# A change to a kernel

A Trainium2 kernel in raw Bass. Each change is traced through the code before it is run; then its result is given, and at the end why.

## The inputs

From the reference program:

~~~python
kernel_name = 'mk_conv_seq_d1_conv_nchw16_r2_d6abf6'
~~~

The reference program's inputs, by name, type and shape:

~~~text
x: float32 [8, 16, 56, 56]
L0_conv_f_ana: float32 [9, 1, 9, 9]
L0_conv_f_syn: float32 [1, 9, 9, 9]
L0_conv_ln1g: float32 [2, 160]
L0_conv_ln1b: float32 [2, 160]
L0_conv_qkvw: float32 [2, 160, 480]
L0_conv_qkvb: float32 [2, 480]
L0_conv_projw: float32 [2, 160, 160]
L0_conv_projb: float32 [2, 160]
L0_conv_rpb: float32 [2, 169, 5]
L0_conv_ln2g: float32 [2, 160]
L0_conv_ln2b: float32 [2, 160]
L0_conv_w1: float32 [2, 160, 640]
L0_conv_b1: float32 [2, 640]
L0_conv_w2: float32 [2, 640, 160]
L0_conv_b2: float32 [2, 160]
L0_conv_linw: float32 [160, 144]
L0_conv_linb: float32 [144]
L0_conv_convw: float32 [16, 160, 1, 1]
L0_conv_convb: float32 [16]
~~~

## The kernel

This version passes the check below. Parts that the changes do not touch are left out, as marked.

~~~python
from contextlib import ExitStack
import concourse.bass as bass
from concourse import mybir
F32 = mybir.dt.float32
F32R = mybir.dt.float32r
ALU = mybir.AluOpType
ACT = mybir.ActivationFunctionType
AX = mybir.AxisListType
B, C, H, W = 8, 16, 56, 56
K, FS, WIN = 9, 9, 7
DIM = K * C + C
HEADS, HD = 5, 32
# ... lines 13 to 18 left out
TT = 2 * W
# ... lines 20 to 22 left out
SN = SR * W
SPI = H // SR
NS = B * SPI
HALF = [(0, 4), (4, 3)]
WT = WIN * WIN
WP = 64
QP = WP + WT
GK = 2 * WT
NG = W // (2 * WIN)
# ... lines 32 to 37 left out
WQ = WT + 1
QN = 16 * WQ
FT = MLP // 128
# ... lines 41 to 51 left out
RB, XW = 4, 32
NB4 = H // RB
XO = W // 2
NP = RB * XO
TB = K * XO
TA = 2 * RB + FS - 2
CJ = 3
# ... lines 59 to 62 left out
def view(t, p0, n, off, dims):
    row = t.shape[-1]
    return bass.AP(tensor=t, offset=p0 * row + off, ap=[[row, n]] + [list(d) for d in dims])
def dram(t, off, dims):
    return bass.AP(tensor=t, offset=off, ap=[list(d) for d in dims])
def reach(engine, sem, value):
    if isinstance(value, int) and value <= 0:
        return
    engine.wait_ge(sem, value)
# ... lines 72 to 76 left out
    def slot(self, use):
        return self.at[use] % self.banks
# ... lines 79 to 82 left out
        return sum(self.weight[m] for m in range(n % self.banks, n, self.banks))
# ... lines 84 to 96 left out
        self.total = [seen.get(s, 0) for s in range(3)]
    def slot(self, use):
        return self.of[use]
    def filled(self, use):
        return self.nth[use]
def split_passes(nc, out, hi, lo, rest, w_hi, w_lo, w_rest, act_moves):
    pairs = [(hi, w_hi), (lo, w_hi), (hi, w_lo), (rest, w_rest)]
    for n, (a, w) in enumerate(pairs):
        lhs, rhs = (w, a) if act_moves else (a, w)
        last = nc.tensor.matmul(out, lhs, rhs, start=(n == 0), stop=(n == len(pairs) - 1))
    return last
# ... lines 108 to 114 left out
        keep = Persistent(nc, ctx)
# ... lines 116 to 141 left out
class Handed:
    def __init__(self, nc, ctx, xs0, ys, f_syn):
# ... lines 144 to 149 left out
        self.xa = self.strips.enter_context(nc.sbuf_tensor("xa", [TT, ST * DIM], F32))
        self.s_xa = self.strips.enter_context(nc.semaphore("xa_in"))
# ... lines 152 to 176 left out
def phase_a(nc, keep, late, x, f_ana, ln1g, ln1b, qkvw, qkvb, projw, projb, rel, relT, ln2g, ln2b, w1, b1, w2, b2,
            linwT, linb, convwT, convb, wmask, xs0):
    with ExitStack() as ctx:
# ... lines 180 to 235 left out
        BIAS = [("qkv", 0, 0, 0), ("w1", 0, 1, 0), ("w1", 0, 1, 512), ("qkv", 1, 0, 0), ("w1", 1, 1, 0), ("w1", 1, 1, 512)]
# ... lines 237 to 528 left out
            def turn(g, q):
                h, bank = q // 2, turn_ps[q % 2]
                reach(pe, s_win, g + 1)
                reach(pe, s_plo, 4 * g + q - 1)
                for w in range(4):
                    off = (4 * (q % 2) + w) * PR * PR + ROW0[h] * PR
                    last = nc.tensor.transpose(bank[0:PART[h], w * 128:(w + 1) * 128], win[:, off:off + PART[h]], keep.ident[:])
                last.then_inc(s_turn, 1)
# ... lines 537 to 611 left out
def phase_b(nc, keep, late, xs0, xs1, ys):
    with ExitStack() as ctx:
# ... lines 614 to 623 left out
        xa, xr = late.xa, sb("xr", [TT, ST * DIM])
        x1, x1b = sb("x1", [TT, ST * DIM]), sb("x1b", [TT, ST * DIM])
        xo, yz = sb("xo", [TT, ST * DIM]), sb("yz", [TT, ST * DIM])
        z1, z2 = sb("z1", [TT, ST * ZW]), sb("z2", [TT, ST * ZW])
        st = [sb(f"st{n}", [TT, ST * 6]) for n in range(2)]
        mean = [sb(f"mean{n}", [TT, ST]) for n in range(2)]
        rs = [sb(f"rs{n}", [TT, ST]) for n in range(2)]
        half, mhalf, by_dim, eps = sb("half", [TT, ST]), sb("mhalf", [TT, ST]), sb("by_dim", [TT, ST]), sb("eps", [TT, ST])
        one = sb("one", [TT, 1])
        ln_tmp = [[sb(f"ln_tmp{n}_{k}", [TT, ST]) for k in range(8)] for n in range(2)]
        std = sb("std", [TT, ST])
        z1t = [sb("z1t_hi", [128, ZN], F32R), sb("z1t_lo", [128, ZN], F32R), sb("z1t_rest", [CK, ZN], F32R)]
# ... lines 636 to 639 left out
        q4, k4 = sb("q4", [128, QN]), sb("k4", [128, QN])
# ... lines 641 to 649 left out
        ht = sb("ht", [128, FT * SN])
        s_xa, s_xr, s_xo, s_yz, s_dup = late.s_xa, sem("xr_in"), sem("xo_out"), sem("yz_out"), sem("dup")
# ... lines 652 to 654 left out
        rm_full = [sem(f"rm_full{n}") for n in range(3)]
        rm_free = [sem(f"rm_free{n}") for n in range(3)]
        shared = [*rm, pt_ps]
        s_st = [sem("stats1"), sem("stats2")]
        s_rs = [sem("rs1"), sem("rs2")]
        s_pow = sem("pow2")
        s_norm = [sem("norm1"), sem("norm2")]
        s_z = [sem("z1_full"), sem("z2_full")]
        s_hi1, s_hi2, s_oth = sem("z1t_hi_done"), sem("z2t_hi_done"), sem("ot_hi_done")
        s_sfull, s_sadd, s_smax, s_ssub = sem("s_full"), sem("s_add"), sem("s_max"), sem("s_sub")
# ... lines 665 to 683 stand in the diff
        def ring_a(i):
            if isinstance(i, int) and i < 0:
                return PRO
            return END if isinstance(i, int) and i == 2 * NS - 1 else RA
        def bank_a(i, use):
            return ra[ring_a(i).slot(use)]
        def a_full(i, use):
            ring = ring_a(i)
            s = ring.slot(use)
            before = 0 if ring is PRO else PRO.fills(s) + i * RA.fills(s)
            return ra_full[s], before + ring.filled(use)
        def a_room(i, use):
            ring = ring_a(i)
            s = ring.slot(use)
            before = 0 if ring is PRO else PRO.frees(s) + i * RA.frees(s)
            return ra_free[s], before + ring.freed_before(use)
        def a_freed(i, use, readers=None):
# ... lines 701 to 735 stand in the diff
        block = ctx.enter_context(nc.Block())
        def bodies(engine, body):
# ... lines 738 to 750 left out
        def _(sp):
# ... lines 752 to 772 left out
            def repeat_margins(b0, nb):
                img, row = HP * HP * DIM, HP * DIM
                for b in range(b0, b0 + nb):
                    sp.dma_start(dram(xs1, b * img + W * DIM, [[row, H], [1, SHIFT * DIM]]),
                                 dram(xs1, b * img, [[row, H], [1, SHIFT * DIM]])).then_inc(s_dup, 16)
                    sp.dma_start(dram(xs1, b * img + H * row, [[row, SHIFT], [1, W * DIM]]),
                                 dram(xs1, b * img, [[row, SHIFT], [1, W * DIM]])).then_inc(s_dup, 16)
                    sp.dma_start(dram(xs1, b * img + H * row + W * DIM, [[row, SHIFT], [1, SHIFT * DIM]]),
                                 dram(xs1, b * img, [[row, SHIFT], [1, SHIFT * DIM]])).then_inc(s_dup, 16)
            def body(i, la, lm, ahead=None):
                if ahead is not None:
# ... lines 784 to 790 stand in the diff
                    nxt = 1 if (isinstance(i, int) and i == NS - 1) or la == 1 else 0
                    load(xr, s_xr, i + 1, nxt)
            load(xr, s_xr, 0, 0)
            late.store_pair(sp, B // 2 - 1, late.tok, late.s_store)
            sp.wait_ge(s_norm[0], 1)
# ... lines 796 to 823 left out
        def _(pool):
# ... lines 825 to 842 left out
            def repeat_rest(t, s, t0=0, nt=ST):
                once = view(t, 0, TT, t0 * ZW + 128, [[ZW, nt], [0, 2], [1, REST]])
                gp.tensor_tensor(view(t, 0, TT, t0 * ZW + DIM, [[ZW, nt], [REST, 2], [1, REST]]), once,
                                 view(one, 0, TT, 0, [[0, nt], [0, 2], [0, REST]]), ALU.mult).then_inc(s, 1)
# ... lines 847 to 864 left out
            def body(i, la, lm, ln):
# ... lines 866 to 868 left out
                if ln is not None:
                    pool.wait_ge(s_norm[0], i + 2)
                    repeat_rest(z1, s_z[0])
                if lm is None and la is None:
                    gp.memset(vb[:], 1.0)
                    for t in pr:
                        gp.memset(t[:], 0.0)
# ... lines 876 to 890 stand in the diff
        @block.scalar
        def _(act):
            act_ = nc.scalar.activation
            def body(i, la, lm, ln):
                m = i - 1
                def front_hi(hf):
                    t0, nt = HALF[hf]
                    for part, dst, rows in (("A", z1t[0], 128), ("C", z1t[2], CR)):
                        use = f"T1{part}{hf}"
                        act.wait_ge(*a_full(i, use))
                        act_(view(dst, 0, rows, t0 * WIN, [[WIN, nt], [WP, 16], [1, WIN]]),
                             view(bank_a(i, use), 0, rows, 0, [[TT, nt], [WIN, 16], [1, WIN]]), ACT.Copy).then_inc(s_hi1, 1)
                def queries(hf):
                    use = f"Q{hf}"
                    act.wait_ge(*a_full(i, use))
                    for odd in range(2):
                        last = act_(qm[:, odd * QN + hf * QH:odd * QN + (hf + 1) * QH], bank_a(i, use)[:, 0:QH], ACT.Copy,
                                    scale=keep.qpair[:, odd:odd + 1])
                    last.then_inc(a_freed(i, use)[0], 1)
                def keys(hf):
# ... lines 911 to 1013 stand in the diff
            v = nc.vector
            def stats(n, x_, i, tiles=range(ST), last=True):
                for t in tiles:
                    ins = v.bn_stats(st[n][:, t * 6:(t + 1) * 6], x_[:, t * DIM:(t + 1) * DIM])
                if last:
                    ins.then_inc(s_st[n], 1)
            def variance(i, hf):
# ... lines 1021 to 1034 left out
            def normalise(n, z, x_, t0, nt):
                for t in range(t0, t0 + nt):
                    ins = v.tensor_scalar(z[:, t * ZW:t * ZW + DIM], x_[:, t * DIM:(t + 1) * DIM],
                                          mean[n][:, t:t + 1], rs[n][:, t:t + 1], ALU.subtract, ALU.mult)
                ins.then_inc(s_norm[n], 1)
# ... lines 1040 to 1049 left out
            def body(i, la, lm, ln):
# ... lines 1051 to 1074 left out
                def scores_less_max(j, n_):
                    n = n_ * NG + j + 1
                    dve.wait_ge(s_sadd, n)
# ... lines 1078 to 1080 left out
                    reach(dve, s_exp, n - 2)
                    v.tensor_tensor(sm[j % 2][:].rearrange("q (g k) -> q g k", k=WT), s3,
                                    view(mx, 0, QP, 0, [[1, 2 * HEADS], [0, WT]]), ALU.subtract).then_inc(s_ssub, 1)
# ... lines 1084 to 1089 stand in the diff
                    v.tensor_tensor(view(os_, 0, QP, 0, [[ZW, 2], [HD, 4], [1, HD]]),
                                    view(so, 0, QP, OC, [[512, 2], [VW, 4], [1, HD]]),
                                    view(rd, 0, QP, 0, [[HEADS, 2], [1, 4], [0, HD]]), ALU.mult)
                    v.tensor_tensor(view(os_, 0, QP, 128, [[ZW, 2], [HD, 3], [1, HD]]),
                                    view(so, 0, QP, OC + 4 * VW, [[512, 2], [0, 3], [1, HD]]),
                                    view(rd, 0, QP, 4, [[HEADS, 2], [0, 3], [0, HD]]), ALU.mult).then_inc(s_od, 1)
                def linear_out(n):
                    use = f"L{n}"
# ... lines 1098 to 1230 stand in the diff
            mm, tr = nc.tensor.matmul, nc.tensor.transpose
            def turn(z, hf, bank_of, room, full, name):
                t0, nt = HALF[hf]
                for part, f0, rows in (("A", 0, 128), ("C", 128, CR)):
                    use = f"{name}{part}{hf}"
                    reach(pe, *room(use))
                    for t in range(nt):
                        c = (t0 + t) * ZW + f0
                        last = tr(bank_of(use)[0:rows, t * TT:(t + 1) * TT], z[:, c:c + rows], keep.ident[0:TT, 0:TT])
                    last.then_inc(full(use), 1)
            def body(i, la, lm, ln):
                m = i - 1
                def room_a(use):
                    reach(pe, *a_room(i, use))
                def filled_a(use, last):
                    last.then_inc(a_full(i, use)[0], 1)
# ... lines 1247 to 1250 left out
                def front_turned(hf):
                    if hf == 0:
                        pe.wait_ge(s_z[0], i + 2)
                    turn(z1, hf, lambda u: bank_a(i, u), lambda u: a_room(i, u), lambda u: a_full(i, u)[0], "T1")
                def front_product(name, hf):
                    c0, n = {"Q": (0, 128), "K": (128, 128), "B": (256, 2 * HD)}[name]
                    use = f"{name}{hf}"
                    if use == "Q0":
                        pe.wait_ge(*a_freed(i, "T1C1"))
                    room_a(use)
# ... lines 1261 to 1280 stand in the diff
                            c0 = row * SX + b * WT
                            h, p = SLOT.index(c0 // GK), c0 // WT % 2
                            rows = slice(row * WP, (row + 1) * WP)
                            for w in range(2):
                                c = j // 2 * QH + w * (4 * WQ) + (2 * (j % 2) + p) * WQ
                                q = qm[rows, h % 2 * QN + c:h % 2 * QN + c + WT] if h < 4 else q4[rows, c:c + WT]
                                k = (kt if h < 4 else k4)[rows, c:c + WT]
# ... lines 1288 to 1306 stand in the diff
                        for p in range(2):
                            for w in range(2):
                                last = mm(so[w * WP:w * WP + WT, p * 512 + OC + h * VW:p * 512 + OC + (h + 1) * VW],
                                          pt[p * WP:p * WP + WT, h * GK + w * WT:h * GK + (w + 1) * WT],
                                          vb[p * WP:p * WP + WT, j * VJ + (w * HEADS + h) * VW:j * VJ + (w * HEADS + h + 1) * VW],
# ... lines 1312 to 1331 stand in the diff
                def mlp_out(n):
                    use = f"W{n}"
                    t0, nt = PAIRS[n]
# ... lines 1335 to 1350 left out
                def linear(ns):
                    for n in ns:
                        use = f"L{n}"
                        t0, nt = LPAIRS[n]
                        room_m(use)
                        for t in range(nt):
                            c = slice((t0 + t) * TT, (t0 + t + 1) * TT)
                            o = bank_m(i, 1, use)[0:TT, t * DIM:(t + 1) * DIM]
# ... lines 1359 to 1456 stand in the diff
        def sb(name, shape, dt=F32):
            return ctx.enter_context(nc.sbuf_tensor(name, shape, dt))
        def sem(name):
            return ctx.enter_context(nc.semaphore(name))
        G, J = 2, CJ
        KC = K * C
        NC = NB4 * C
        YB = NB4 + 2
# ... lines 1465 to 1669 left out
    src = {k.replace("L0_conv_", ""): np.asarray(v) for k, v in inputs.items()}
    def padded_pairs(x):
        rows = np.zeros((B // 2, C, 2, PW, PW), x.dtype)
# ... lines 1673 to 1675 left out
        rows = np.zeros((3 * WIN, PR, K + 1, WIN), f.dtype)
# ... lines 1677 to 1681 left out
        rows = np.zeros((2, TA, XW, K, XO), f.dtype)
# ... lines 1683 to 1718 left out
~~~

## The check

Each version is built for the chip and then run in the instruction-level simulator with its race detector on. The run must end, and the outputs must be finite and agree with the reference within bounds. A version can fail by a data race, a semaphore race, a deadlock, NaN or inf, wrong values, a read of memory that it has not written, or a refusal by the build. The simulator fills memory that was never written with NaN and refuses most reads of bytes that still belong to an earlier tile.

## Change 1, to the kernel above

~~~diff
--- before.py
+++ after.py
@@ -665,19 +665,18 @@
         s_exp, s_ptf, s_pte, s_of, s_rec, s_od = (sem("exp_done"), sem("pt_full"), sem("pt_out"), sem("o_full"),
                                                   sem("o_rec"), sem("o_done"))
         s_x1b, s_std, s_xm = sem("x1b_done"), sem("std_done"), sem("x_mean")
-        FRONT = ["T1A0", "T1C0", "T1A1", "T1C1", "Q0", "K0", "B0", "V0", "Q1", "V1", "K1", "V2", "V3", "B1"]
+        FRONT = ["T1A0", "T1C0", "T1A1", "T1C1", "Q0", "K0", "B0", "V0", "V1", "Q1", "K1", "B1", "V2", "V3", "OT0"]
         PRO = Ring(FRONT, 3, {})
-        RA = Ring(["T1A0", "T1C0", "T1A1", "T1C1", "OT0", "Q0", "K0", "OT1", "B0", "V0", "Q1", "OT2", "V1", "OT3", "K1",
-                   "P0", "P1", "P2", "V2", "V3", "B1", "T2A1", "T2C1"], 3, {})
-        END = Ring(["OT0", "OT1", "OT2", "OT3", "P0", "P1", "P2", "T2A1", "T2C1"], 3, {})
+        RA = Ring(["OT1", "T1A0", "T1C0", "T1A1", "T1C1", "Q0", "K0", "B0", "V0", "V1", "OT2", "OT3", "P0", "P1", "P2",
+                   "Q1", "K1", "B1", "V2", "V3", "OT0", "T2A1", "T2C1"], 3, {})
+        END = Ring(["OT1", "OT2", "OT3", "P0", "P1", "P2", "T2A1", "T2C1"], 3, {})
         PAIRS = [(0, 2), (2, 1), (3, 1), (4, 1), (5, 1), (6, 1)]
         LPAIRS = [(0, 2), (2, 2), (4, 2), (6, 1)]
-        T2 = [("T2A0", 1), ("T2C0", 2)]
-        MLP_USES = [(f"G{g}", g % 3) for g in range(2 * FT)] + [(f"W{n}", (n + 1) % 2) for n in range(len(PAIRS))]
-        LIN_USES = [("L0", 1), ("L1", 0), ("L2", 2), ("L3", 1)]
-        T2_LIN = [("T2A0", 0), ("T2C0", 2)]
-        RM0 = Slots(T2)
-        RM = [Slots(MLP_USES + T2), Slots(MLP_USES + LIN_USES + T2_LIN)]
+        T2_USES = [("T2A0", 1), ("T2C0", 0)]
+        G_USES = [(f"G{g}", n) for g, n in enumerate((2, 1, 0, 2, 1, 0, 1, 2, 0, 1))]
+        L_USES = [("L0", 2), ("L1", 0), ("L2", 1), ("L3", 2)]
+        W_USES = [(f"W{n}", n % 2) for n in range(len(PAIRS))]
+        RM = [Slots(T2_USES + G_USES + W_USES), Slots(T2_USES + G_USES + L_USES + W_USES)]
         RS_STEPS = [5, 3]
         PROJ = [(0, 1), (1, 3), (4, 3)]
         QH = QN // 2
@@ -701,35 +700,31 @@
             ring = ring_a(i)
             s, n = a_room(i, use)
             return s, n + (ring.weight[ring.at[use]] if readers is None else readers)
-        def ring_m(i, lm):
-            return RM0 if lm is None else RM[lm]
         def bank_m(i, lm, use):
-            return shared[ring_m(i, lm).slot(use)]
+            return shared[RM[lm].slot(use)]
         def m_before(i, lm, slot):
-            if lm is None:
-                return 0
-            per = [r.total[slot] for r in (RM0, *RM)]
-            return per[0] + ((i - 1) * per[1] if lm == 0 else NS * per[1] + (i - NS - 1) * per[2])
+            per = [r.total[slot] for r in RM]
+            return (i - 1) * per[0] if lm == 0 else NS * per[0] + (i - NS - 1) * per[1]
         def m_count(i, lm, use):
-            ring = ring_m(i, lm)
+            ring = RM[lm]
             return m_before(i, lm, ring.slot(use)) + ring.filled(use)
         def m_full(i, lm, use):
-            return rm_full[ring_m(i, lm).slot(use)], m_count(i, lm, use)
+            return rm_full[RM[lm].slot(use)], m_count(i, lm, use)
         def m_freed(i, lm, use):
-            return rm_free[ring_m(i, lm).slot(use)], m_count(i, lm, use)
+            return rm_free[RM[lm].slot(use)], m_count(i, lm, use)
         def m_room(i, lm, use):
-            return rm_free[ring_m(i, lm).slot(use)], m_count(i, lm, use) - 1
-        def t2_half_freed(i, lm):
-            return rm_free[2], m_before(i, lm, 2)
+            return rm_free[RM[lm].slot(use)], m_count(i, lm, use) - 1
         def turned_full(i, lm, use):
-            return m_full(i, lm, use) if use[-1] == "0" else a_full(i, use)
+            return m_full(i, lm, use) if use[-1] == "0" else a_full(i - 1, use)
         def turned_bank(i, lm, use):
-            return bank_m(i, lm, use) if use[-1] == "0" else bank_a(i, use)
+            return bank_m(i, lm, use) if use[-1] == "0" else bank_a(i - 1, use)
+        def turned_room(i, lm, use):
+            return m_room(i, lm, use) if use[-1] == "0" else a_room(i - 1, use)
         def turned_freed(i, lm, use):
-            return m_freed(i, lm, use) if use[-1] == "0" else a_freed(i, use)
-        def m_linear_freed(i):
+            return m_freed(i, lm, use) if use[-1] == "0" else a_freed(i - 1, use)
+        def linear_freed(i):
             if isinstance(i, int) and i <= NS + 1:
-                return rm_free[0], 0
+                return rm_free[2], 0
             return m_freed(i - 1, 1, "L3")
         def hi2(i, n):
             return 4 * i + n
@@ -784,7 +779,7 @@
                     sp.wait_ge(s_norm[0], i + 2)
                     load(xa, s_xa, i + 2, ahead)
                 if lm is not None:
-                    sp.wait_ge(*m_freed(i, lm, "W5" if lm == 0 else "L3"))
+                    sp.wait_ge(*m_freed(i, lm, "W5"))
                     store(i - 1, lm)
                 if la is not None and not (isinstance(i, int) and i == 2 * NS - 1):
                     sp.wait_ge(*a_freed(i, "P2"))
@@ -876,15 +871,23 @@
                     gp.tensor_copy(view(gather, 0, QP, 0, [[WT, 2], [1, WT]]),
                                    view(keep.ident, 0, QP, 0, [[WP, 2], [1, WT]]))
                     gp.tensor_copy(gather[:, GK:QP], keep.ident[0:QP, WT:WP]).then_inc(s_clear, 1)
-                if la is not None:
-                    for hf, (t0, nt) in enumerate(HALF):
-                        pool.wait_ge(s_rs[1], RS_STEPS[1] * (2 * i + hf + 1))
-                        gp.tensor_tensor(rs[1][:, t0:t0 + nt], ln_tmp[1][5][:, t0:t0 + nt], mhalf[:, 0:nt], ALU.pow).then_inc(s_pow, 1)
-                        pool.wait_ge(s_norm[1], 2 * i + hf + 1)
-                        repeat_rest(z2, s_z[1], t0, nt)
-                        if la == 1:
-                            pool.wait_ge(*m_freed(i, lm, "W5"))
-                            base_second(i, hf, t0, nt)
+                def power(hf):
+                    t0, nt = HALF[hf]
+                    pool.wait_ge(s_rs[1], RS_STEPS[1] * (2 * i + hf + 1))
+                    gp.tensor_tensor(rs[1][:, t0:t0 + nt], ln_tmp[1][5][:, t0:t0 + nt], mhalf[:, 0:nt], ALU.pow).then_inc(s_pow, 1)
+                def turned_rest(hf):
+                    pool.wait_ge(s_norm[1], 2 * i + hf + 1)
+                    repeat_rest(z2, s_z[1], *HALF[hf])
+                if la is not None:
+                    power(0)
+                    turned_rest(0)
+                    power(1)
+                    if la == 1:
+                        pool.wait_ge(*m_freed(i, lm, "L3" if lm == 1 else "W5"))
+                        base_second(i, 0, *HALF[0])
+                    turned_rest(1)
+                    if la == 1:
+                        base_second(i, 1, *HALF[1])
                 if la == 0:
                     base_first()
             bodies(pool, body)
@@ -911,103 +914,103 @@
                     use = f"K{hf}"
                     act.wait_ge(*a_full(i, use))
                     act_(kt[:, hf * QH:(hf + 1) * QH], bank_a(i, use)[:, 0:QH], ACT.Copy).then_inc(a_freed(i, use)[0], 1)
-                def fifth_head(hf, n, parts=(0, 1)):
+                def fifth_head(hf):
                     use = f"B{hf}"
-                    act.wait_ge(*a_full(n, use))
+                    act.wait_ge(*a_full(i, use))
                     dims = [[2 * WQ, 4], [1, WT]]
-                    for p in parts:
-                        act_(view(q4, p * WP, HD, hf * QH + p * WQ, dims), view(bank_a(n, use), 0, HD, p * WQ, dims), ACT.Copy,
+                    for p in range(2):
+                        act_(view(q4, p * WP, HD, hf * QH + p * WQ, dims), view(bank_a(i, use), 0, HD, p * WQ, dims), ACT.Copy,
                              scale=float(HD) ** -0.5)
-                        last = act_(view(k4, p * WP, HD, hf * QH + p * WQ, dims), view(bank_a(n, use), HD, HD, p * WQ, dims),
+                        last = act_(view(k4, p * WP, HD, hf * QH + p * WQ, dims), view(bank_a(i, use), HD, HD, p * WQ, dims),
                                     ACT.Copy)
-                    if p == 1:
-                        last.then_inc(a_freed(n, use)[0], 1)
+                    last.then_inc(a_freed(i, use)[0], 1)
                 def values(j, n):
                     use = f"V{j}"
                     act.wait_ge(*a_full(n, use))
                     act_(view(vb, 0, QP, j * VJ, [[VW, 2 * HEADS], [1, HD]]),
                          view(bank_a(n, use), 0, QP, 0, [[HD, 2 * HEADS], [1, HD]]), ACT.Copy).then_inc(a_freed(n, use)[0], 1)
-                def exps(j):
-                    act.wait_ge(s_ssub, i * NG + j + 1)
+                def exps(j, n):
+                    act.wait_ge(s_ssub, n * NG + j + 1)
                     act_(view(pr[j % 2], 0, QP, 0, [[WP, 2 * HEADS], [1, WT]]), view(sm[j % 2], 0, QP, 0, [[WT, 2 * HEADS], [1, WT]]),
                          ACT.Exp).then_inc(s_exp, 1)
-                def weights_out(j):
-                    act.wait_ge(s_ptf, i * NG + j + 1)
+                def weights_out(j, n):
+                    act.wait_ge(s_ptf, n * NG + j + 1)
                     act_(pt[:], pt_ps[0:QP, 0:HEADS * GK], ACT.Copy).then_inc(s_pte, 1)
                 def outputs_hi(j):
-                    use = f"OT{j}"
-                    act.wait_ge(*a_full(i, use))
+                    use, n = f"OT{j}", m if j == 0 else i
+                    act.wait_ge(*a_full(n, use))
                     for dst, rows, c0 in ((ot[0], 128, 0), (ot[2], CR, 2 * QP)):
                         for p in range(2):
                             last = act_(view(dst, 0, rows, (2 * j + p) * WIN, [[W, 2], [TT, WIN], [1, WIN]]),
-                                        view(bank_a(i, use), 0, rows, c0 + p * QP, [[WP, 2], [WIN, WIN], [1, WIN]]), ACT.Copy)
+                                        view(bank_a(n, use), 0, rows, c0 + p * QP, [[WP, 2], [WIN, WIN], [1, WIN]]), ACT.Copy)
                     last.then_inc(s_oth, 1)
-                def t_hi(n, hf):
+                def t_hi(hf):
                     t0, nt = HALF[hf]
                     for part, dst, rows in (("A", z2t[0], 128), ("C", z2t[2], CR)):
                         use = f"T2{part}{hf}"
-                        act.wait_ge(*turned_full(n, lm, use))
-                        act_(dst[0:rows, t0 * TT:(t0 + nt) * TT], turned_bank(n, lm, use)[0:rows, 0:nt * TT],
+                        act.wait_ge(*turned_full(i, lm, use))
+                        act_(dst[0:rows, t0 * TT:(t0 + nt) * TT], turned_bank(i, lm, use)[0:rows, 0:nt * TT],
                              ACT.Copy).then_inc(s_hi2, 1)
-                if lm is not None:
-                    for g in range(2 * FT):
-                        hf, f = divmod(g, FT)
-                        t0, nt = HALF[hf]
-                        use = f"G{g}"
-                        act.wait_ge(*m_full(i, lm, use))
-                        act_(ht[:, f * SN + t0 * TT:f * SN + (t0 + nt) * TT], bank_m(i, lm, use)[:, 0:nt * TT],
-                             ACT.Gelu_apprx_tanh).then_inc(m_freed(i, lm, use)[0], 1)
-                        if g == 0 and la is not None:
-                            values(3, i - 1)
-                        if g == 2:
-                            t_hi(m, 1)
-                        if g == 4 and la is not None:
-                            fifth_head(1, i - 1, (0,))
-                    if la is not None:
-                        fifth_head(1, i - 1, (1,))
-                elif la is not None:
-                    values(3, i - 1)
-                    fifth_head(1, i - 1)
-                if la is not None:
-                    exps(0)
-                    exps(1)
+                def gelu(g):
+                    hf, f = divmod(g, FT)
+                    t0, nt = HALF[hf]
+                    use = f"G{g}"
+                    act.wait_ge(*m_full(i, lm, use))
+                    act_(ht[:, f * SN + t0 * TT:f * SN + (t0 + nt) * TT], bank_m(i, lm, use)[:, 0:nt * TT],
+                         ACT.Gelu_apprx_tanh).then_inc(m_freed(i, lm, use)[0], 1)
+                if lm is not None:
+                    t_hi(0)
+                if la is not None:
+                    weights_out(1, i)
+                    exps(2, i)
+                    values(2, m)
+                    values(3, m)
+                if lm is not None:
+                    gelu(0)
+                    gelu(1)
+                    gelu(2)
+                if la is not None:
+                    outputs_hi(0)
+                if lm is not None:
+                    t_hi(1)
+                    gelu(3)
+                    gelu(4)
+                if la is not None:
+                    weights_out(2, i)
+                if lm is not None:
+                    gelu(5)
+                    gelu(6)
+                if la is not None:
+                    outputs_hi(1)
+                if lm is not None:
+                    gelu(7)
+                    gelu(8)
+                    gelu(9)
+                if la is not None:
+                    exps(3, i)
                 if ln is not None:
                     front_hi(0)
-                if la is not None:
-                    weights_out(0)
-                    exps(2)
-                if ln is not None:
                     front_hi(1)
-                if la is not None:
-                    weights_out(1)
-                    outputs_hi(0)
-                if ln is not None:
                     queries(0)
-                if la is not None:
-                    weights_out(2)
-                if ln is not None:
                     keys(0)
-                if la is not None:
-                    outputs_hi(1)
-                    exps(3)
-                if ln is not None:
-                    fifth_head(0, i)
+                    fifth_head(0)
+                if la is not None:
+                    weights_out(3, i)
+                if ln is not None:
                     values(0, i)
-                if la is not None:
-                    weights_out(3)
+                    exps(0, i + 1)
+                    values(1, i)
+                if la is not None:
+                    outputs_hi(2)
+                if ln is not None:
+                    weights_out(0, i + 1)
+                if la is not None:
+                    outputs_hi(3)
                 if ln is not None:
                     queries(1)
-                if la is not None:
-                    outputs_hi(2)
-                if ln is not None:
-                    values(1, i)
-                if la is not None:
-                    outputs_hi(3)
-                if ln is not None:
                     keys(1)
-                    values(2, i)
-                if la is not None:
-                    t_hi(i, 0)
+                    fifth_head(1)
+                    exps(1, i + 1)
             bodies(act, body)
         @block.vector
         def _(dve):
@@ -1084,6 +1087,8 @@
                 def outputs(j):
                     n = i * NG + j + 1
                     dve.wait_ge(s_of, n)
+                    if j < 2 or ln is not None:
+                        dve.wait_ge(s_sfull, n + 2)
                     v.reciprocal(view(rd, 0, QP, 0, [[HEADS, 2], [1, HEADS]]),
                                  view(so, 0, QP, OC + HD, [[512, 2], [VW, HEADS]])).then_inc(s_rec, 1)
                     dve.wait_ge(s_rec, n)
@@ -1098,133 +1103,134 @@
                     t0, nt = LPAIRS[n]
                     dve.wait_ge(*m_full(i, 1, use))
                     if n == 0:
-                        dve.wait_ge(*m_freed(i, 1, "W4"))
-                        dve.wait_ge(*m_freed(i, 1, "W5"))
                         dve.wait_ge(s_std, m - NS + 1)
+                        dve.wait_ge(s_x1b, m + 1)
+                        reach(dve, s_yz, 64 * (m - NS))
                     for t in range(nt):
                         cols = slice((t0 + t) * DIM, (t0 + t + 1) * DIM)
                         ins = v.scalar_tensor_tensor(yz[:, cols], bank_m(i, 1, use)[0:TT, t * DIM:(t + 1) * DIM],
-                                                     std[:, t0 + t:t0 + t + 1], yz[:, cols], ALU.mult, ALU.add)
+                                                     std[:, t0 + t:t0 + t + 1], x1b[:, cols], ALU.mult, ALU.add)
                     ins.then_inc(m_freed(i, 1, use)[0], 1)
                 def outputs_lo(j):
-                    use = f"OT{j}"
+                    use, n = f"OT{j}", m if j == 0 else i
                     dve.wait_ge(s_oth, i * NG + j + 1)
                     for dst, src, p0, rows, c0 in ((ot[1], ot[0], 0, 128, 0), (ot[2], ot[2], REST, REST, 2 * QP)):
                         for p in range(2):
                             o = (2 * j + p) * WIN
                             dims = [[W, 2], [TT, WIN], [1, WIN]]
                             ins = v.tensor_tensor(view(dst, p0, rows, o, dims),
-                                                  view(bank_a(i, use), p0, rows, c0 + p * QP, [[WP, 2], [WIN, WIN], [1, WIN]]),
+                                                  view(bank_a(n, use), p0, rows, c0 + p * QP, [[WP, 2], [WIN, WIN], [1, WIN]]),
                                                   view(src, p0, rows, o, dims).bitcast(F32), ALU.subtract)
-                    ins.then_inc(a_freed(i, use)[0], 1)
-                def t_lo(n, hf):
+                    ins.then_inc(a_freed(n, use)[0], 1)
+                def t_lo(hf):
                     t0, nt = HALF[hf]
                     cols = slice(t0 * TT, (t0 + nt) * TT)
                     for k, (part, dst, src, rows) in enumerate((("A", z2t[1], z2t[0], slice(0, 128)),
                                                                ("C", z2t[2], z2t[2], slice(REST, 2 * REST)))):
                         use = f"T2{part}{hf}"
-                        dve.wait_ge(s_hi2, hi2(n, 2 * hf + k + 1))
-                        v.tensor_tensor(dst[rows, cols], turned_bank(n, lm, use)[rows, 0:nt * TT], src[rows, cols].bitcast(F32),
-                                        ALU.subtract).then_inc(turned_freed(n, lm, use)[0], 1)
+                        dve.wait_ge(s_hi2, hi2(m, 2 * hf + k + 1))
+                        v.tensor_tensor(dst[rows, cols], turned_bank(i, lm, use)[rows, 0:nt * TT], src[rows, cols].bitcast(F32),
+                                        ALU.subtract).then_inc(turned_freed(i, lm, use)[0], 1)
                 def mlp_out(n):
                     use = f"W{n}"
                     t0, nt = PAIRS[n]
                     dve.wait_ge(*m_full(i, lm, use))
                     if n == 0:
-                        dve.wait_ge(s_x1b, m + 1)
                         if lm == 0:
+                            dve.wait_ge(s_x1b, m + 1)
                             reach(dve, s_xo, 32 * m)
                         else:
-                            reach(dve, s_yz, 64 * (m - NS))
+                            for k in range(1, len(LPAIRS)):
+                                dve.wait_ge(*m_freed(i, 1, f"L{k}"))
                     cols = slice(t0 * DIM, (t0 + nt) * DIM)
-                    v.tensor_tensor((xo if lm == 0 else yz)[:, cols], bank_m(i, lm, use)[0:TT, 0:nt * DIM], x1b[:, cols],
-                                    ALU.add).then_inc(m_freed(i, lm, use)[0], 1)
+                    v.tensor_tensor((xo if lm == 0 else yz)[:, cols], bank_m(i, lm, use)[0:TT, 0:nt * DIM],
+                                    (x1b if lm == 0 else yz)[:, cols], ALU.add).then_inc(m_freed(i, lm, use)[0], 1)
+                def residual(n):
+                    use = f"P{n}"
+                    dve.wait_ge(*a_full(i, use))
+                    cols = slice(PROJ[n][0] * DIM, sum(PROJ[n]) * DIM)
+                    v.tensor_tensor(x1[:, cols], bank_a(i, use)[0:TT, 0:PROJ[n][1] * DIM], xr[:, cols],
+                                    ALU.add).then_inc(a_freed(i, use)[0], 1)
+                def x1_stats(n, last):
+                    dve.wait_ge(*a_freed(i, f"P{n}"))
+                    stats(1, x1, i, range(PROJ[n][0], sum(PROJ[n])), last)
+                if la is not None:
+                    scores_biased(2, i, la)
+                    scores_less_max(2, i)
+                if lm is not None:
+                    t_lo(0)
+                    dve.wait_ge(s_pow, 2 * m + 2)
+                    normalise(1, z2, x1, *HALF[1])
                 if lm == 1:
-                    dve.wait_ge(s_pow, 2 * m + 2)
-                    reach(dve, *m_linear_freed(i))
+                    reach(dve, *linear_freed(i))
                     v.reciprocal(std[:], rs[1][:]).then_inc(s_std, 1)
                 if ln is not None:
                     dve.wait_ge(s_xa, 32 * (i + 2))
                     stats(0, xa, i + 1)
+                if la is not None:
+                    outputs(0)
+                if la is not None:
+                    outputs_lo(0)
+                if lm is not None:
+                    t_lo(1)
                 if lm is None and la is None:
                     clear_turned()
                 if la is not None:
-                    scores_biased(0, i, la)
-                if lm is not None:
-                    t_lo(m, 1)
-                if la is not None:
-                    scores_less_max(0, i)
-                    scores_biased(1, i, la)
-                    scores_less_max(1, i)
+                    scores_biased(3, i, la)
+                    scores_less_max(3, i)
+                    outputs(1)
                 if ln is not None:
                     dve.wait_ge(s_rs[0], RS_STEPS[0] * (i + 2))
                     normalise(0, z1, xa, 0, ST)
                 if lm is None and la is None:
                     clear_rest()
+                if la is not None:
+                    outputs_lo(1)
+                if lm == 1:
+                    for n in range(len(LPAIRS)):
+                        linear_out(n)
+                if ln is not None:
+                    front_lo(0)
                 if lm is not None:
                     mlp_out(0)
-                if la is not None:
-                    scores_biased(2, i, la)
-                    scores_less_max(2, i)
-                if ln is not None:
-                    front_lo(0)
+                if ln is not None:
+                    front_lo(1)
                 if lm is not None:
                     mlp_out(1)
-                if la is not None:
-                    outputs(0)
-                if ln is not None:
-                    front_lo(1)
-                if lm == 1:
+                if lm is not None:
                     mlp_out(2)
-                if la is not None:
-                    scores_biased(3, i, la)
-                    outputs_lo(0)
-                    outputs(1)
-                    scores_less_max(3, i)
-                    outputs_lo(1)
+                if ln is not None:
+                    scores_biased(0, i + 1, ln)
+                    scores_less_max(0, i + 1)
+                if la is not None:
                     outputs(2)
+                    outputs_lo(2)
                     outputs(3)
-                    outputs_lo(2)
-                if lm is not None:
-                    mlp_out(2 + lm)
-                if la is not None:
                     outputs_lo(3)
                 if lm is not None:
-                    mlp_out(3 + lm)
+                    mlp_out(3)
+                    mlp_out(4)
                 if la is not None:
                     dve.wait_ge(s_xr, 32 * (i + 1))
                     reach(dve, s_x1b, i)
-                    def residual(n):
-                        use = f"P{n}"
-                        dve.wait_ge(*a_full(i, use))
-                        cols = slice(PROJ[n][0] * DIM, sum(PROJ[n]) * DIM)
-                        v.tensor_tensor(x1[:, cols], bank_a(i, use)[0:TT, 0:PROJ[n][1] * DIM], xr[:, cols],
-                                        ALU.add).then_inc(a_freed(i, use)[0], 1)
-                    def x1_stats(n, last):
-                        dve.wait_ge(*a_freed(i, f"P{n}"))
-                        stats(1, x1, i, range(PROJ[n][0], sum(PROJ[n])), last)
                     residual(0)
                     residual(1)
                     x1_stats(0, False)
                     x1_stats(1, True)
                     variance(i, 0)
                     residual(2)
-                if lm is not None:
-                    mlp_out(4 + lm)
+                if ln is not None:
+                    scores_biased(1, i + 1, ln)
                 if la is not None:
                     dve.wait_ge(s_pow, 2 * i + 1)
                     normalise(1, z2, x1, *HALF[0])
+                if ln is not None:
+                    scores_less_max(1, i + 1)
+                if la is not None:
                     x1_stats(2, True)
-                if lm == 0:
+                    variance(i, 1)
+                if lm is not None:
                     mlp_out(5)
-                if lm == 1:
-                    for n in range(4):
-                        linear_out(n)
-                if la is not None:
-                    variance(i, 1)
-                    t_lo(i, 0)
-                    dve.wait_ge(s_pow, 2 * i + 2)
-                    normalise(1, z2, x1, *HALF[1])
             bodies(dve, body)
         @block.tensor
         def _(pe):
@@ -1261,20 +1267,20 @@
                     filled_a(use, split_passes(nc, bank_a(i, use)[0:n, 0:QH], *[view(t, 0, t.shape[0], hf * 4 * WP, [[8 * WP, 2], [WP, 4], [1, WQ]])
                                                  for t in z1t],
                                                *[w[:, c0:c0 + n] for w in keep.w["qkv", ln]], True))
-                def values(j):
+                def values(j, n, l):
                     use = f"V{j}"
-                    room_a(use)
-                    wv = [w[:, 2 * DIM:3 * DIM] for w in keep.w["qkv", ln]]
+                    reach(pe, *a_room(n, use))
+                    wv = [w[:, 2 * DIM:3 * DIM] for w in keep.w["qkv", l]]
                     for w in range(2):
                         c = slice((8 * w + 2 * j) * WP, (8 * w + 2 * j) * WP + QP + 1)
-                        last = split_passes(nc, bank_a(i, use)[0:QP + 1, w * DIM:(w + 1) * DIM], *[t[:, c] for t in z1t], *wv, False)
-                    filled_a(use, last)
+                        last = split_passes(nc, bank_a(n, use)[0:QP + 1, w * DIM:(w + 1) * DIM], *[t[:, c] for t in z1t], *wv, False)
+                    last.then_inc(a_full(n, use)[0], 1)
                 def scores(j, n):
                     if j % 2 == 0:
                         for name in "QKB":
                             pe.wait_ge(*a_freed(n - 1, f"{name}{j // 2}"))
                     reach(pe, s_sadd, n * NG + j)
-                    reach(pe, s_od, n * NG + {0: 0, 1: 0, 2: 0, 3: 1}[j])
+                    reach(pe, s_od, n * NG + j - 2)
                     pe.nop(nofuse=True)
                     for b in range(HEADS):
                         for row in range(2):
@@ -1288,19 +1294,18 @@
                                 last = mm(so[w * WP:w * WP + WT, row * 512 + b * WT:row * 512 + (b + 1) * WT], q, k,
                                           start=True, stop=True)
                     last.then_inc(s_sfull, 1)
-                def weights_turned(j):
-                    n = i * NG + j
-                    pe.wait_ge(s_exp, n + 1)
-                    reach(pe, s_pte, n)
-                    if j == 0 and lm is not None:
-                        pe.wait_ge(*m_freed(i, lm, "G8"))
+                def weights_turned(j, n):
+                    pe.wait_ge(s_exp, n * NG + j + 1)
+                    reach(pe, s_pte, n * NG + j)
+                    if lm is not None and j > 1:
+                        pe.wait_ge(*m_freed(i, lm, "G3" if j == 2 else "G7" if lm == 0 else "L3"))
                     for h in range(HEADS):
                         last = tr(pt_ps[:, h * GK:h * GK + QP], pr[j % 2][:, SLOT[h] * 2 * WP:(SLOT[h] + 1) * 2 * WP], gather[:])
                     last.then_inc(s_ptf, 1)
                 def outputs(j):
                     pe.wait_ge(s_pte, i * NG + j + 1)
-                    pe.wait_ge(*a_freed(i - 1, f"V{j}"))
-                    pe.wait_ge(s_sadd, i * NG + (3 if j == 0 else 4))
+                    pe.wait_ge(*a_freed(m, f"V{j}"))
+                    pe.wait_ge(s_sadd, i * NG + (j + 2 if ln is not None else min(j + 2, NG)))
                     reach(pe, s_od, i * NG + j)
                     pe.nop(nofuse=True)
                     for h in range(HEADS):
@@ -1312,20 +1317,25 @@
                                           start=True, stop=True)
                     last.then_inc(s_of, 1)
                 def outputs_turned(j):
-                    use = f"OT{j}"
+                    use, n = f"OT{j}", m if j == 0 else i
                     pe.wait_ge(s_od, i * NG + j + 1)
-                    room_a(use)
+                    reach(pe, *a_room(n, use))
                     for f0, rows, c0 in ((0, 128, 0), (128, CR, 2 * QP)):
                         for p in range(2):
-                            last = tr(bank_a(i, use)[0:rows, c0 + p * QP:c0 + (p + 1) * QP],
+                            last = tr(bank_a(n, use)[0:rows, c0 + p * QP:c0 + (p + 1) * QP],
                                       os_[:, p * ZW + f0:p * ZW + f0 + rows], keep.ident[0:QP, 0:QP])
-                    filled_a(use, last)
+                    last.then_inc(a_full(n, use)[0], 1)
                 def mlp_in(gs):
                     for g in gs:
                         use = f"G{g}"
                         hf, f = divmod(g, FT)
                         t0, nt = HALF[hf]
                         room_m(use)
+                        if g % FT == 0:
+                            pe.wait_ge(*turned_freed(i, lm, f"T2A{hf}"))
+                            pe.wait_ge(*turned_freed(i, lm, f"T2C{hf}"))
+                        if la is not None and g in (0, 7):
+                            pe.wait_ge(s_pte, i * NG + (2 if g == 0 else 3))
                         last = split_passes(nc, bank_m(i, lm, use)[:, 0:nt * TT], *[t[:, t0 * TT:(t0 + nt) * TT] for t in z2t],
                                             *[w[:, f * 128:(f + 1) * 128] for w in keep.w["w1", lm]], True)
                         filled_m(use, last)
@@ -1359,98 +1369,87 @@
                             last = split_passes(nc, o, z2t[0][:, c], z2t[1][:, c], z2t[2][0:CR, c],
                                                 keep.lin[0][:], keep.lin[1][:], keep.lin[2][0:CR, :], False)
                         filled_m(use, last)
-                def mlp_turned(n, hf):
-                    turn(z2, hf, lambda u: turned_bank(n, lm, u),
-                         lambda u: m_room(n, lm, u) if hf == 0 else a_room(n, u), lambda u: turned_full(n, lm, u)[0], "T2")
-                if lm is not None:
-                    pe.wait_ge(*t2_half_freed(i, lm))
+                def mlp_turned(hf):
+                    pe.wait_ge(s_z[1], 2 * m + hf + 1)
+                    turn(z2, hf, lambda u: turned_bank(i, lm, u), lambda u: turned_room(i, lm, u),
+                         lambda u: turned_full(i, lm, u)[0], "T2")
+                if la is not None:
+                    outputs(0)
+                    scores(2, i)
+                if lm is not None:
+                    mlp_turned(0)
+                if la is not None:
+                    weights_turned(1, i)
+                    values(2, m, la)
+                    values(3, m, la)
+                if lm is not None:
                     mlp_in(range(3))
-                    pe.wait_ge(s_z[1], 2 * m + 2)
-                    mlp_turned(m, 1)
+                if la is not None:
+                    outputs_turned(0)
+                if lm is not None:
+                    mlp_turned(1)
                     mlp_in(range(3, FT))
                 if la is not None:
-                    scores(1, i)
-                if lm is not None:
-                    pe.wait_ge(*a_freed(m, "T2A1"))
-                    pe.wait_ge(*a_freed(m, "T2C1"))
-                    mlp_in(range(FT, 2 * FT))
+                    outputs(1)
+                    scores(3, i)
+                    weights_turned(2, i)
+                if lm is not None:
+                    mlp_in(range(FT, FT + 2))
+                if la is not None:
+                    outputs_turned(1)
+                if lm is not None:
+                    mlp_in(range(FT + 2, 2 * FT))
+                if lm == 1:
+                    linear(range(len(LPAIRS)))
+                if ln is not None:
+                    front_turned(0)
                 if lm is not None:
                     mlp_out(0)
-                if la is not None:
-                    scores(2, i)
-                if ln is not None:
-                    front_turned(0)
-                if la is not None:
-                    weights_turned(0)
-                if lm is not None:
-                    mlp_out(1)
-                if la is not None:
-                    outputs(0)
                 if ln is not None:
                     front_turned(1)
                 if lm is None and la is None:
                     pe.wait_ge(s_clear, 2)
-                if la is not None:
-                    weights_turned(1)
-                if lm == 1:
+                if lm is not None:
+                    mlp_out(1)
+                if ln is not None:
+                    front_product("Q", 0)
+                    front_product("K", 0)
+                    front_product("B", 0)
+                if lm is not None:
                     mlp_out(2)
                 if la is not None:
-                    outputs_turned(0)
-                    scores(3, i)
-                if ln is not None:
-                    front_product("Q", 0)
-                if la is not None:
-                    outputs(1)
-                    weights_turned(2)
-                if ln is not None:
-                    front_product("K", 0)
-                if la is not None:
-                    outputs_turned(1)
-                if ln is not None:
-                    front_product("B", 0)
-                if la is not None:
                     outputs(2)
                 if ln is not None:
-                    values(0)
-                if la is not None:
-                    weights_turned(3)
-                if ln is not None:
-                    front_product("Q", 1)
+                    scores(0, i + 1)
+                if la is not None:
+                    weights_turned(3, i)
+                if ln is not None:
+                    values(0, i, ln)
+                    values(1, i, ln)
                 if la is not None:
                     outputs_turned(2)
-                if ln is not None:
-                    values(1)
                 if la is not None:
                     outputs(3)
-                if lm is not None:
-                    mlp_out(2 + lm)
+                if ln is not None:
+                    scores(1, i + 1)
+                    weights_turned(0, i + 1)
+                if lm is not None:
+                    mlp_out(3)
                 if la is not None:
                     outputs_turned(3)
                 if lm is not None:
-                    mlp_out(3 + lm)
-                if ln is not None:
-                    front_product("K", 1)
+                    mlp_out(4)
                 if la is not None:
                     pe.wait_ge(*a_freed(i, "OT3"))
                     projection(0)
                     projection(1)
-                if la is not None:
                     projection(2)
-                if lm is not None:
-                    mlp_out(4 + lm)
-                if ln is not None:
-                    values(2)
-                    scores(0, i + 1)
-                if lm == 0:
+                if ln is not None:
+                    front_product("Q", 1)
+                    front_product("K", 1)
+                    front_product("B", 1)
+                if lm is not None:
                     mlp_out(5)
-                if lm == 1:
-                    linear(range(4))
-                if la is not None:
-                    pe.wait_ge(s_z[1], 2 * i + 1)
-                    mlp_turned(i, 0)
-                if ln is not None:
-                    values(3)
-                    front_product("B", 1)
             bodies(pe, body)
 def phase_c(nc, keep, late, out):
     with ExitStack() as ctx:
~~~

### Trace

1. The hunks, in order.
- Tables: new `FRONT`, `RA`, `END` orders for the three `ra` banks. `RM0` goes. T2, G, L and W uses get new slots in `shared = [*rm, pt_ps]`, with slot 2 being `pt_ps`.
- Helpers: the odd T2 half now belongs to ring `i - 1`; `turned_room` and `linear_freed` are new.
- SP: the store always waits for `W5`.
- Pool: `power(1)` now precedes the base work, and the wait before `base_second` becomes `L3` or `W5`.
- ACT: reordered; `exps(0)`, `exps(1)` and `weights_out(0)` for `i + 1` run in body `i`.
- DVE: reordered; a new `s_sfull` wait in `outputs`; `linear_out` reads `x1b`, and `mlp_out` then adds to `yz`.
- PE: reordered; new thresholds on `s_od`, `s_sadd` and `s_pte`.

2. Ring A. `RA` indices are OT1 0, T1A0 1, T1C0 2, T1A1 3, T1C1 4, Q0 5, K0 6, B0 7, V0 8, V1 9, OT2 10, OT3 11, P0..P2 12..14, Q1 15, K1 16, B1 17, V2 18, V3 19, OT0 20, T2A1 21, T2C1 22. PE in body i issues OT1, T1*, Q0, K0, B0, V0, V1, OT2, OT3, P*, Q1, K1, B1. Body i+1 then issues V2, V3, OT0 (with `m`) and the T2 half (with `i - 1`). This is the list order. In body -1 `PRO` gives T1*, Q0, K0, B0, V0, V1, Q1, K1, B1; body 0 adds V2, V3, OT0, and has no T2 because `lm` is None. `END` omits OT0 because step 2*NS-1 has no successor. In body 2*NS, T2A1 resolves through ring 2*NS-1, which is `END`. The orders agree.

3. Ring A rooms, modulo 3. T1A0 (slot 1) follows T2C1, freed by `t_lo(1)`. T1C1 (slot 1) follows T1A0, whose drain by `front_lo(0)` precedes `front_lo(1)`. V0 (2) follows Q0, V1 (0) follows K0, OT2 (1) follows B0, OT3 (2) follows V0, P0 (0) follows V1. Q1, K1, B1 follow P0, P1, P2. DVE runs all three `residual` calls without waiting on Q1, so no cycle arises there.

4. Shared slots. G slots are 2,1,0,2,1,0,1,2,0,1, and T2A0 is in 1, T2C0 in 0. Could G0 overwrite `pt_ps` before it is drained? G0 waits `s_pte` for `i * NG + 2`, which is `weights_out(1)`. G7 waits for `+ 3`, after turn 2. `weights_turned(2)` waits for G3, and `weights_turned(3)` for G7 or, with `lm == 1`, L3. L0 follows G7 and L3 follows L0, so L3 covers the bank. In body 2*NS, with no `la`, the earlier `outputs(3)` already waited `s_pte` for its fourth drain. L1 and L2 are in slots 0 and 1 after G8 and G9; W0 and W1 follow them; the next T2A0 and T2C0 follow W5 and W4. `m_before` starts at zero for i = 1 and needs no `RM0` term.

5. The `so` banks hold both scores and outputs. The Trainium skill's PSUM page says a TensorE write and a VectorE access in one bank and quadrant collide even at different columns. PE order is outputs(0), scores(2), outputs(1), scores(3), outputs(2), scores(0,i+1), outputs(3), scores(1,i+1). scores(2) waits `s_od` only for `i*NG + 0`, so can it write while DVE reads outputs(0)? DVE waits `dve.wait_ge(s_sfull, n + 2)` with n = i*NG+1. That is i*NG+3, exactly the completion of scores(2), so the read begins after it.

6. The same, onward. outputs(1) waits `s_sadd` for i*NG+3 (scores 2 read) and `s_od` for +1. scores(3) needs `s_od` +1. outputs(2) needs `s_sadd` +4 and `s_od` +2. outputs(3) needs `s_sadd` +5 when `ln` exists, covering scores(0,i+1). scores(1,i+1) asks `s_od` for (i+1)*4-1 = i*4+3. In the final attention body `min(j + 2, NG)` caps the wait, and `j < 2 or ln is not None` skips scores that never come. Both sides match.

7. The softmax buffers. `exps(j)` rewrites `pr[j % 2]`. On ACT, `exps(2,i)` follows `weights_out(0,i)` of the previous body, `exps(3)` follows `weights_out(1)`, `exps(0,i+1)` follows `weights_out(2)`, and `exps(1,i+1)` follows `weights_out(3)`. Each waits `s_ptf`, so the PE read has ended. For `pt`, PE turns j+1 only after outputs(j), and the skill's TensorE page has MATMULs completing in program order; `weights_out(j+1)` therefore lands after the last read.

8. Operand halves. Q0/K0/B0 products for i+1 follow scores(0) and (1) of step i; Q1/K1/B1 follow scores(2) and (3). V0 follows outputs(0), V1 outputs(1), and V2/V3 run in the next body after all earlier outputs. V2/V3 still need the old `z1t`; T1A0, which permits `front_hi` to overwrite it, is later on PE. They use `la` in body i, which is the same step's layer.

9. First trip. `exps(0,0)` runs in body -1 over `pr` that Pool zeroes. PE waits `s_clear` for 2 before Q0, and the chain through scores(0,0), `s_sadd`, `s_ssub` reaches ACT, so the memset is ordered first. V0 and V1 reach `vb` through the same wait.

10. Possible cycle at a middle trip. The beginning of body i needs `t_lo(0)` (T2 half 0, with `s_z[1]` at 2m+1 from body m), then `normalise(1, z2, x1, *HALF[1])` after `s_pow` 2m+2. Pool issues `power(1)` before its base work, then `turned_rest(1)` after that normalise; PE's second turn waits 2m+2. Does Pool's `L3` wait hold this up? It names body m's L3, already reachable without the next body; at m = NS it names W5 of the same body, and DVE's tail now stops at `variance(i, 1)`. No cycle.

11. The late part of the trip. DVE does `front_lo(0)`, W0, `front_lo(1)`, W1, W2, scores 0 of i+1, then outputs(2). PE gives T1 half 0, W0, T1 half 1, W1, Q0/K0/B0, W2, outputs(2), scores(0,i+1), turn 3, V0, V1, OT2, outputs(3), scores(1,i+1). ACT reaches `exps(0,i+1)` after `weights_out(3)` and `values(0)`; all producers lie earlier. OT2's drain precedes DVE `outputs(3)`, so `os_` is free, and that call's `s_sfull` target i*4+6 is scores(1,i+1), issued before OT3. W5 follows W3 in slot 1, and DVE reaches `mlp_out(3)` before it.

12. `yz` and `x1b`. `linear_out(0)` waits `s_x1b`, `s_std` and the earlier `s_yz` store, then writes `yz`. W0 reads it after L1, L2, L3; L3 shares slot 2 with L0 and counts past it, so all four writes are covered. Pool overwrites `x1b` after L3 (the last reader when `lm == 1`) or W5 (when `lm == 0`). SP stores after W5, now the final write. The sum is the same three terms in another order.

13. `z2` half 1 is now written in the next body, before `residual(0)` alters `x1`; its earlier readers were drained by `t_lo(1)`. `std` is computed from `rs[1]` before `variance(i, 0)` lets Pool rewrite it. The bodies of `base_first`, `base_second` and `scores_biased` are left out, so nothing is concluded from them.

14. No fault was met. The riskiest new access is DVE's read of outputs in `so` with scores(j+2) already queued on PE; `dve.wait_ge(s_sfull, n + 2)` together with `reach(pe, s_od, n * NG + j - 2)` closes it. The forecast is a pass, with the remaining doubt in the omitted helpers.

Verdict before the run: it passes the check (chance of passing: 77 in 100).

### Result

The version passed the check.

## Why change 1 passed

A near version deadlocked:

~~~text
DeadlockException: Deadlock detected!
simulate(): machine quiescent with 34 timeline(s) still parked — deadlock:
  core 0 I-1792: parked on SemWait { wait: SyncWait { sync_type: semaphore, id: 158, ant_name: Some("rm_free1"), wait_mode: sem_ge_imm, wait_value: Some(535), wait_reg: None }, receive_overhead_ns: 0 }
  core 0 I-2136: parked on SemWait { wait: SyncWait { sync_type: semaphore, id: 163, ant_name: Some("rs2"), wait_mode: sem_ge_imm, wait_value: Some(381), wait_reg: None }, receive_overhead_ns: 35 }
[cut]
~~~

From that version to this one (the hunks that bear on the fault; 13 others are left out):

~~~diff
--- before.py
+++ after.py
@@ -1305,5 +1306,5 @@
                     pe.wait_ge(s_pte, i * NG + j + 1)
                     pe.wait_ge(*a_freed(m, f"V{j}"))
-                    pe.wait_ge(s_sadd, i * NG + j + 2)
+                    pe.wait_ge(s_sadd, i * NG + (j + 2 if ln is not None else min(j + 2, NG)))
                     reach(pe, s_od, i * NG + j)
                     pe.nop(nofuse=True)
~~~

The most fragile place is the last attention body, where `ln` is None. PE's `outputs(j)` must wait until DVE has read the scores occupying the `so` banks. In the usual order `scores(0, i + 1)` precedes `outputs(3)`, so its target is `i * NG + 5`. In the last attention body no `scores_biased(0, i + 1, ln)` runs, and `s_sadd` stops at `i * NG + 4`. The passing line is `i * NG + (j + 2 if ln is not None else min(j + 2, NG))`.

The near version has a bare `i * NG + j + 2`. Its message fits the last step. With `RS_STEPS[1]` = 3, 381 = 3 × 127, which is `power(0)` at i = 63. That is 2*NS-1, since seven tiles of 112 rows give 14 rows a strip and NS = 32. `rm_free1` at 535 is 32·8 + 30·9 + 9, the `W5` of body 63, likely SP's store wait. PE would sit at `outputs(3)` waiting for 257 when `s_sadd` ends at 256. So W3 to W5 and the projections are never issued, and `variance` never runs. PE's own entry is not among the lines shown. The rule comes from the code: a wait target must be reachable by increments that the final body really makes.

DVE's `s_sfull` wait has the matching guard, `if j < 2 or ln is not None`.

On a chip. No chip run of this version is shown, and a pass in the simulator leaves that open.

The trace in hindsight. The forecast was right. Step 6 decided it: it worked `outputs(3)` out to +5 and closed the final body with `min(j + 2, NG)`, the line the near version lacks. Step 10 is false where it says "DVE's tail now stops at `variance(i, 1)`": the body ends with `mlp_out(5)` after that call. The no-cycle finding survives, because Pool issues `power(1)` before its base wait and DVE's `mlp_out(5)` waits only for PE's W5. Step 14 names the `so` read as riskiest; the cap of step 6 is the nearer hazard. Step 12's "Pool overwrites `x1b`" rests on `base_second`, which is left out, and step 3 rests on ring counters left out. The pass settles the doubt about the omitted helpers for the simulator only.

To carry over. When a reordering makes a stage wait on work of the next iteration, work out each such wait in the last iteration, where that work is not issued, and compare its target with the final count.
